# W3 weight-tile loads moved from the gpsimd queue to the sync queue, with their own completion signalling

A Trainium2 kernel in raw Bass, reviewed for correctness before it was run.

## The reference

~~~python
import numpy as np
import jax
import jax.numpy as jnp
def _softmax(x, axis=-1):
    return jax.nn.softmax(x, axis=axis)
def _gelu(x):
    return jax.nn.gelu(x, approximate=True)
def _silu(x):
    return jax.nn.silu(x)
def _sigmoid(x):
    return jax.nn.sigmoid(x)
def _layernorm(x, axis=-1, eps=1e-05):
    m = jnp.mean(x, axis=axis, keepdims=True)
    v = jnp.var(x, axis=axis, keepdims=True)
    return (x - m) / jnp.sqrt(v + eps)
def _scatter_add(tgt, idx, src, axis=0):
    return tgt.at[idx].add(src)
def _segment_sum(src, seg, n):
    return jax.ops.segment_sum(src, seg, n)
kernel_name = 'mk_adaln_ffn_d2_seqx_r8_23f270'
def setup_inputs(seed: int=0):
    np.random.seed(seed)
    _w = jnp.asarray
    def _rec_inputs():
        import jax
        import jax.numpy as jnp
        _rk = jax.random.key(seed)
        x = -0.0002919 + 1 * jax.random.normal(jax.random.fold_in(_rk, 1), (2, 512, 128), jnp.float32)
        _lenS = 512 - jax.random.randint(jax.random.fold_in(_rk, 7), (2,), 0, max(1, 512 // 4) + 1, jnp.int32)
        _lenS2 = 512 - jax.random.randint(jax.random.fold_in(_rk, 8), (2,), 0, max(1, 512 // 4) + 1, jnp.int32)
        cond_1024 = 0.0061147 + 1.02565 * jax.random.normal(jax.random.fold_in(_rk, 11), (2, 128), jnp.float32)
        _validS = jnp.arange(512)[None, :] < _lenS[:, None]
        _validS2 = jnp.arange(512)[None, :] < _lenS2[:, None]
        _causal = jnp.tril(jnp.ones((512, 512), dtype=bool))
        mask_Bx1x1xS_ff0 = jnp.where(jnp.ones((2, 1, 1, 512), dtype=bool), 0.0, -1000000000.0).astype(jnp.float32)
        return (x, cond_1024, mask_Bx1x1xS_ff0)
    x, cond_1024, mask_Bx1x1xS_ff0 = _rec_inputs()
    def _L0_cond_setup():
        import jax, jax.numpy as jnp
        import numpy as np
        EMBED = 128
        HEADS = 16
        HDIM = EMBED // HEADS
        MASK_OUT = -10000.0
        def _split_heads(t):
            B, T, _ = t.shape
            return t.reshape(B, T, HEADS, HDIM).transpose(0, 2, 1, 3)
        key = jax.random.key(seed)
        ks = jax.random.split(key, 12)
        B, S = (4, 1023)
        scale = 0.02
        return {'word_hidden_states': jax.random.normal(ks[0], (B, S, EMBED), jnp.float32), 'image_hidden_states': jax.random.normal(ks[1], (B, EMBED), jnp.float32), 'attention_mask': jnp.zeros((B, 1, 1, S), jnp.float32), 'c_attn_w': jax.random.normal(ks[2], (EMBED, 3 * EMBED), jnp.float32) * scale, 'c_attn_b': jnp.zeros((3 * EMBED,), jnp.float32), 'c_proj_w': jax.random.normal(ks[3], (EMBED, EMBED), jnp.float32) * scale, 'c_proj_b': jnp.zeros((EMBED,), jnp.float32), 'uk_w': jax.random.normal(ks[4], (EMBED, EMBED), jnp.float32) * scale, 'uk_b': jnp.zeros((EMBED,), jnp.float32), 'uv_w': jax.random.normal(ks[5], (EMBED, EMBED), jnp.float32) * scale, 'uv_b': jnp.zeros((EMBED,), jnp.float32)}
    _L0_cond_all = _L0_cond_setup()
    _L0_cond_in = {k: v for k, v in _L0_cond_all.items() if k in ('c_attn_w', 'c_attn_b', 'c_proj_w', 'c_proj_b', 'uk_w', 'uk_b', 'uv_w', 'uv_b')}
    del _L0_cond_all
    def _L0_ffn_setup():
        import jax, jax.numpy as jnp
        import numpy as np
        D_MODEL = 128
        D_HIDDEN = 512
        NUM_EXPERT = 8
        TOP_K = 2
        B, N = (1, 1024)
        def _expert_mlp(x, W1, b1, W2, b2, W3, b3):
            h = jax.nn.gelu(jnp.einsum('bnd,dh->bnh', x, W1) + b1, approximate=False)
            h = jax.nn.gelu(jnp.einsum('bnh,hk->bnk', h, W2) + b2, approximate=False)
            return jnp.einsum('bnh,hd->bnd', h, W3) + b3
        key = jax.random.key(seed)
        ks = jax.random.split(key, 8)
        s1 = 1.0 / np.sqrt(D_MODEL)
        s2 = 1.0 / np.sqrt(D_HIDDEN)
        return {'x': jax.random.normal(ks[0], (B, N, D_MODEL), jnp.float32), 'expert_tokens': jax.random.normal(ks[1], (NUM_EXPERT, D_MODEL), jnp.float32), 'W1': jax.random.normal(ks[2], (NUM_EXPERT, D_MODEL, D_HIDDEN), jnp.float32) * s1, 'b1': jnp.zeros((NUM_EXPERT, D_HIDDEN), jnp.float32), 'W2': jax.random.normal(ks[3], (NUM_EXPERT, D_HIDDEN, D_HIDDEN), jnp.float32) * s2, 'b2': jnp.zeros((NUM_EXPERT, D_HIDDEN), jnp.float32), 'W3': jax.random.normal(ks[4], (NUM_EXPERT, D_HIDDEN, D_MODEL), jnp.float32) * s2, 'b3': jnp.zeros((NUM_EXPERT, D_MODEL), jnp.float32)}
    _L0_ffn_all = _L0_ffn_setup()
    _L0_ffn_in = {k: v for k, v in _L0_ffn_all.items() if k in ('expert_tokens', 'W1', 'b1', 'W2', 'b2', 'W3', 'b3')}
    del _L0_ffn_all
    def _L1_cond_setup():
        import jax, jax.numpy as jnp
        import numpy as np
        import math
        IN_F = 128
        OUT_F = 128
        B = 16
        L = 512
        key = jax.random.key(seed)
        k1, k2, k3 = jax.random.split(key, 3)
        Efou = jax.random.normal(k1, (B, L, IN_F), dtype=jnp.float32)
        y = jax.random.normal(k2, (B, IN_F), dtype=jnp.float32)
        weight = jax.random.normal(k3, (1, OUT_F, IN_F, 1), dtype=jnp.float32)
        return {'Efou': Efou, 'y': y, 'weight': weight}
    _L1_cond_all = _L1_cond_setup()
    _L1_cond_in = {k: v for k, v in _L1_cond_all.items() if k in ('weight',)}
    del _L1_cond_all
    def _L1_ffn_setup():
        import jax, jax.numpy as jnp
        import numpy as np
        N_EXP = 8
        TOP_K = 2
        CAPACITY_FACTOR = 1.25
        key = jax.random.key(seed)
        ks = jax.random.split(key, 5)
        B, T, D = (4, 128, 128)
        H = 4 * D
        E = N_EXP
        x = jax.random.normal(ks[0], (B, T, D), jnp.float32)
        gate_w = jax.random.normal(ks[1], (D, E), jnp.float32) * 0.02
        c_fc = jax.random.normal(ks[2], (E, D, H), jnp.float32) * 0.02
        fc_bias = jnp.zeros((E, 1, H), jnp.float32)
        c_proj = jax.random.normal(ks[3], (E, H, D), jnp.float32) * 0.02
        proj_bias = jnp.zeros((E, 1, D), jnp.float32)
        return dict(x=x, gate_w=gate_w, c_fc=c_fc, fc_bias=fc_bias, c_proj=c_proj, proj_bias=proj_bias)
    _L1_ffn_all = _L1_ffn_setup()
    _L1_ffn_in = {k: v for k, v in _L1_ffn_all.items() if k in ('gate_w', 'c_fc', 'fc_bias', 'c_proj', 'proj_bias')}
    del _L1_ffn_all
    return {'x': x, 'cond_1024': cond_1024, 'mask_Bx1x1xS_ff0': mask_Bx1x1xS_ff0, 'L0_cond_c_attn_w': _L0_cond_in['c_attn_w'], 'L0_cond_c_attn_b': _L0_cond_in['c_attn_b'], 'L0_cond_c_proj_w': _L0_cond_in['c_proj_w'], 'L0_cond_c_proj_b': _L0_cond_in['c_proj_b'], 'L0_cond_uk_w': _L0_cond_in['uk_w'], 'L0_cond_uk_b': _L0_cond_in['uk_b'], 'L0_cond_uv_w': _L0_cond_in['uv_w'], 'L0_cond_uv_b': _L0_cond_in['uv_b'], 'L0_ffn_expert_tokens': _L0_ffn_in['expert_tokens'], 'L0_ffn_W1': _L0_ffn_in['W1'], 'L0_ffn_b1': _L0_ffn_in['b1'], 'L0_ffn_W2': _L0_ffn_in['W2'], 'L0_ffn_b2': _L0_ffn_in['b2'], 'L0_ffn_W3': _L0_ffn_in['W3'], 'L0_ffn_b3': _L0_ffn_in['b3'], 'L1_cond_weight': _L1_cond_in['weight'], 'L1_ffn_gate_w': _L1_ffn_in['gate_w'], 'L1_ffn_c_fc': _L1_ffn_in['c_fc'], 'L1_ffn_fc_bias': _L1_ffn_in['fc_bias'], 'L1_ffn_c_proj': _L1_ffn_in['c_proj'], 'L1_ffn_proj_bias': _L1_ffn_in['proj_bias']}
def reference(x, cond_1024, mask_Bx1x1xS_ff0, L0_cond_c_attn_w, L0_cond_c_attn_b, L0_cond_c_proj_w, L0_cond_c_proj_b, L0_cond_uk_w, L0_cond_uk_b, L0_cond_uv_w, L0_cond_uv_b, L0_ffn_expert_tokens, L0_ffn_W1, L0_ffn_b1, L0_ffn_W2, L0_ffn_b2, L0_ffn_W3, L0_ffn_b3, L1_cond_weight, L1_ffn_gate_w, L1_ffn_c_fc, L1_ffn_fc_bias, L1_ffn_c_proj, L1_ffn_proj_bias):
    import jax
    import jax.numpy as jnp
    def _L0_cond_ref(word_hidden_states, image_hidden_states, attention_mask, c_attn_w, c_attn_b, c_proj_w, c_proj_b, uk_w, uk_b, uv_w, uv_b):
        import jax, jax.numpy as jnp
        import numpy as np
        EMBED = 128
        HEADS = 16
        HDIM = EMBED // HEADS
        MASK_OUT = -10000.0
        def _split_heads(t):
            B, T, _ = t.shape
            return t.reshape(B, T, HEADS, HDIM).transpose(0, 2, 1, 3)
        B, S, _ = word_hidden_states.shape
        qkv = word_hidden_states @ c_attn_w + c_attn_b
        q_word, k_word, v_word = jnp.split(qkv, 3, axis=-1)
        img = image_hidden_states[:, None, :]
        k_img = img @ uk_w.T + uk_b
        v_img = img @ uv_w.T + uv_b
        k = jnp.concatenate([k_img, k_word], axis=1)
        v = jnp.concatenate([v_img, v_word], axis=1)
        q = _split_heads(q_word)
        k = _split_heads(k)
        v = _split_heads(v)
        scores = jnp.einsum('bhqd,bhkd->bhqk', q, k) / jnp.sqrt(jnp.float32(HDIM))
        qi = jnp.arange(S)[:, None]
        kj = jnp.arange(S + 1)[None, :]
        causal = kj <= qi + 1
        scores = jnp.where(causal[None, None], scores, jnp.float32(MASK_OUT))
        zero_col = jnp.zeros(attention_mask.shape[:-1] + (1,), attention_mask.dtype)
        mask = jnp.concatenate([zero_col, attention_mask], axis=-1)
        scores = scores + mask
        attn = jax.nn.softmax(scores, axis=-1)
        out = jnp.einsum('bhqk,bhkd->bhqd', attn, v)
        out = out.transpose(0, 2, 1, 3).reshape(B, S, EMBED)
        out = out @ c_proj_w + c_proj_b
        return out
    def _L0_ffn_ref(x, expert_tokens, W1, b1, W2, b2, W3, b3):
        import jax, jax.numpy as jnp
        import numpy as np
        D_MODEL = 128
        D_HIDDEN = 512
        NUM_EXPERT = 8
        TOP_K = 2
        B, N = (1, 1024)
        def _expert_mlp(x, W1, b1, W2, b2, W3, b3):
            h = jax.nn.gelu(jnp.einsum('bnd,dh->bnh', x, W1) + b1, approximate=False)
            h = jax.nn.gelu(jnp.einsum('bnh,hk->bnk', h, W2) + b2, approximate=False)
            return jnp.einsum('bnh,hd->bnd', h, W3) + b3
        scores = jnp.einsum('bnd,ed->bne', x, expert_tokens)
        _, topk_idx = jax.lax.top_k(scores, TOP_K)
        outputs = jnp.zeros_like(x)
        num_expert = W1.shape[0]
        for i in range(num_expert):
            w = jnp.mean((topk_idx == i).astype(x.dtype), axis=-1, keepdims=True)
            y = _expert_mlp(x, W1[i], b1[i], W2[i], b2[i], W3[i], b3[i])
            outputs = outputs + y * w
        return outputs
    def _L1_cond_ref(Efou, y, weight):
        import jax, jax.numpy as jnp
        import numpy as np
        import math
        IN_F = 128
        OUT_F = 128
        B = 16
        L = 512
        b, img_size, in_f = Efou.shape
        out_f = weight.shape[1]
        scale = 1.0 / math.sqrt(in_f)
        w = scale * weight[:, :, :, 0] * y[:, None, :]
        dnorm = jax.lax.rsqrt(jnp.sum(w * w, axis=2, keepdims=True) + 1e-08)
        w = w * dnorm
        E = Efou.reshape(b, in_f, img_size)
        x = jnp.einsum('boi,bil->bol', w, E)
        return x.reshape(b, img_size, out_f)
    def _L1_ffn_ref(x, gate_w, c_fc, fc_bias, c_proj, proj_bias):
        import jax, jax.numpy as jnp
        import numpy as np
        N_EXP = 8
        TOP_K = 2
        CAPACITY_FACTOR = 1.25
        B, T, D = x.shape
        n = B * T
        E, k = (N_EXP, TOP_K)
        cap = int(CAPACITY_FACTOR * n * k / E)
        xt = x.reshape(n, D)
        logits = xt @ gate_w
        top_logits, top_idx = jax.lax.top_k(logits, k)
        masked = jnp.full_like(logits, -jnp.inf)
        masked = masked.at[jnp.arange(n)[:, None], top_idx].set(top_logits)
        router_probs = jax.nn.softmax(masked, axis=-1)
        exp_mask = jax.nn.one_hot(top_idx, E, dtype=jnp.int32)
        exp_mask = jnp.transpose(exp_mask, (1, 0, 2))
        exp_rank = jnp.cumsum(exp_mask.reshape(k * n, E), axis=0) - 1
        exp_rank = exp_rank.reshape(k, n, E)
        exp_mask = exp_mask * (exp_rank < cap).astype(jnp.int32)
        used_capacity = jnp.sum(exp_mask, axis=(0, 1))
        exp_rank = jnp.sum(exp_mask * exp_rank, axis=-1)
        exp_weights = exp_mask.astype(x.dtype) * router_probs[None]
        rank_oh = jax.nn.one_hot(exp_rank, cap, dtype=x.dtype)
        cb_weight = jnp.einsum('kne,knc->nec', exp_weights, rank_oh)
        sec_mask = (cb_weight != 0).astype(x.dtype)
        exp_batches = jnp.einsum('nec,nd->ecd', sec_mask, xt)
        h = jnp.einsum('ecd,edh->ech', exp_batches, c_fc) + fc_bias
        h = jax.nn.gelu(h, approximate=False)
        exp_out = jnp.einsum('ech,ehd->ecd', h, c_proj) + proj_bias
        out = jnp.einsum('nec,ecd->nd', cb_weight, exp_out)
        return out.reshape(B, T, D)
    x = x + _L0_ffn_ref(_L0_cond_ref(x, cond_1024, mask_Bx1x1xS_ff0, L0_cond_c_attn_w, L0_cond_c_attn_b, L0_cond_c_proj_w, L0_cond_c_proj_b, L0_cond_uk_w, L0_cond_uk_b, L0_cond_uv_w, L0_cond_uv_b), L0_ffn_expert_tokens, L0_ffn_W1, L0_ffn_b1, L0_ffn_W2, L0_ffn_b2, L0_ffn_W3, L0_ffn_b3)
    x = x + _L1_ffn_ref(_L1_cond_ref(x, cond_1024, L1_cond_weight), L1_ffn_gate_w, L1_ffn_c_fc, L1_ffn_fc_bias, L1_ffn_c_proj, L1_ffn_proj_bias)
    return x
_drawn_inputs = setup_inputs
def setup_inputs(seed=0):
    import zlib
    import numpy as np
    out = dict(_drawn_inputs(seed))
    spreads = {'L0_cond_c_attn_b': (0.0, 0.615),
     'L0_cond_c_proj_b': (0.0, 0.1),
     'L0_cond_uk_b': (0.0, 0.8),
     'L0_cond_uv_b': (0.0, 0.8),
     'L0_ffn_b1': (0.0, 0.358),
     'L0_ffn_b2': (0.0, 0.1),
     'L0_ffn_b3': (0.0, 0.1),
     'L1_ffn_fc_bias': (0.0, 0.47),
     'L1_ffn_proj_bias': (0.0, 0.1)}
    factors = {'L0_cond_c_attn_w': 2.936, 'L0_cond_uk_w': 8.0, 'L0_cond_uv_w': 5.741, 'L0_ffn_W1': 2.865}
    for name, (base, spread) in spreads.items():
        noise = np.random.default_rng([zlib.crc32(name.encode()), seed]).standard_normal(out[name].shape)
        drawn = base * np.exp(spread * noise) if base else spread * noise
        out[name] = jnp.asarray(drawn.astype(out[name].dtype))
    for name, factor in factors.items():
        out[name] = (out[name] * factor).astype(out[name].dtype)
    return out
~~~

## The kernel before

This version passed the check below.

Parts that the change does not touch are left out, as marked.

~~~python
from contextlib import ExitStack
import concourse.bass as bass
from concourse import mybir
ALU = mybir.AluOpType
ACT = mybir.ActivationFunctionType
F32 = mybir.dt.float32
BF16 = mybir.dt.bfloat16
F16 = mybir.dt.float16
I32 = mybir.dt.int32
U32 = mybir.dt.uint32
AX_X = mybir.AxisListType.X
P = 128
B, S, D = 2, 512, 128
R = S // P
H, HD = 16, 8
G = 4
NG = H // G
KC = S // P
E = 8
HID = 512
HC = HID // P
SM_SCALE = float(HD) ** -0.5
MASKED = -30000.0
Q_PART = (0, 0, 0, 1, 1, 2)
K_PART = (0, 1, 2, 0, 1, 0)
ROWS = len(Q_PART) * HD
MASK_ROW = 64
MAX_ROW = 96
SLOTS = 4
ONES2 = 1.0 + 16256 / 2 ** 23
IMG = 32
LEAD = 7
GATHERED = 3
SLOTS0 = B * S
NB = (2 * B * S + E * (P - 1) + LEAD) // P
NSTORED = NB - 2
CAP = int(1.25 * B * S * 2 / E)
CT = -(-CAP // P)
LAST = CAP - (CT - 1) * P
CLEAR_RUN = 4
N_CLEAR0 = 4
N_ZERO0 = N_CLEAR0 + 2
N_CLEAR = 2
IN_UP = 16.0
W_UP = 128.0
DOWN = 1.0 / (IN_UP * W_UP)
PRODUCTS = ((0, 0), (0, 1), (1, 0))
W_TILES = HC * HC + 2 * HC
PAIRS = E // 2
W3_FIRST = HC + (PAIRS - 1) * HC
LAST_PAIR = W3_FIRST + HC
W_RING = 4
CHUNKS = E * CAP // P
PER_PAIR = CHUNKS // PAIRS
assert CHUNKS * P == E * CAP and PER_PAIR * PAIRS == CHUNKS and E * CAP % (2 * P) == 0
DROPPED = 4 * CHUNKS * P
EARLY = 4
SPLIT_AT = 6
# ... lines 59 to 61 left out
N_ROWS = ROW_IMG + B
# ... lines 63 to 68 left out
UNITS = score_units()
NU = len(UNITS)
P_RING = 8
O_RING = 6
LAG = 2
def build(nc, x, cond, mask, attn_w, attn_b, proj_w, proj_b, uk_w, uk_b, uv_w, uv_b,
          et, W1, b1, W2, b2, W3, b3, l1w, gate_w, c_fc, fc_b, c_proj, pr_b, out):
    ctx = ExitStack()
    with ctx:
        def dram(name, shape, dt):
            return nc.dram_tensor(name, shape, dt).ap()
        def sem(name):
            return ctx.enter_context(nc.semaphore(name))
# ... lines 82 to 88 left out
        def sb(name, shape, dt=F32, stack=ctx):
            return stack.enter_context(nc.sbuf_tensor(name, shape, dt))
# ... lines 91 to 110 left out
        w1_sb = [[w1_all[q][:, m * E * P:(m + 1) * E * P] for q in range(2)] for m in range(HC)]
        w_ring = [sb(f"w_ring{n}", [P, E * P]) for n in range(W_RING)]
        x_sb = sb("x_sb", [P, B, R, D])
        sent = sb("sent", [P, B, 2, R, D + 1])
# ... lines 115 to 123 left out
        by_place = lambda t: t.rearrange("p (b r n) -> p b r n", b=B, r=R)
        place_no = by_place(w_ring[0][:, :])
        onehot_back = [by_place(w_ring[1 + n][:, :]) for n in range(2)]
        place_id = sb("place_id", [P, 2, 2])
        iota_e = sb("iota_e", [P, R, E])
# ... lines 129 to 216 left out
            h2 = sb("h2", [P, 2, 2, HID], F16, f0)
            y_sb = sb("y_sb", [P, 2, D], F32, f0)
        tg = sb("tg", [P, (E - EARLY) // 2, PER_PAIR, D])
        tgT = sb("tgT", [P, 2, 2, CAP], F16)
        hT = sb("hT", [P, 2, 2, HC, CAP], F16)
        z_sb = [w1_all[n // 3][:, :].bitcast(F32)[:, n % 3 * PER_PAIR * D:(n % 3 + 1) * PER_PAIR * D]
                .rearrange("p (c d) -> p c d", c=PER_PAIR) for n in range(PAIRS)]
        within16 = w_ring[0][:, :].bitcast(F16)[:, 0:2 * B * R * P].rearrange("p (n w) -> p n w", w=P)
        chunk16 = w_ring[1][:, :].bitcast(F16)[:, 0:2 * B * R * CHUNKS].rearrange("p (n c) -> p n c", c=CHUNKS)
        def own_chunks(e):
            first = 0 if e % 2 == 0 else CAP // P
            last = CT - 1 if e % 2 == 0 else 0
            return [(first + t, 0, P, t * P) if e % 2 == 0 else (first + t, 0, P, t * P - (P - LAST))
                    for t in range(CT) if t != last] + [
                    (first + last, 0 if e % 2 == 0 else P - LAST, LAST if e % 2 == 0 else P,
                     last * P)]
        spare = w_ring[3][:, :].bitcast(F16).rearrange("p (s q n) -> p s q n", s=2, q=2)
        def halves(raw, e, n):
            at = spare[:, n] if e == 0 else raw[:, e - 1].bitcast(F16).rearrange("p (q n) -> p q n", q=2)
            return [at[:, q, :] for q in range(2)]
        cp_flat = cp_sb[:, :, :, :].rearrange("p e c d -> p e (c d)")
        l1_raw = (fc_sb[:, :, :], cp_flat)
        fc16, cp16 = ([[halves(raw, e, n)[q] for e in range(E)] for q in range(2)] for n, raw in enumerate(l1_raw))
        onehot = [t[:, 0:B * R * CAP].rearrange("p (q n) -> p q n", q=B * R)
                  for t in (w2_sb[2][1], w2_sb[3][1])]
        xc16 = [w2_sb[3][0][:, q * B * R * D:(q + 1) * B * R * D].rearrange("p (b n) -> p b n", b=B)
                for q in range(2)]
        h1_32 = w2_sb[2][0][:, :].bitcast(F32)[:, 0:HC * CAP].rearrange("p (c n) -> p c n", c=HC)
        def sems(names):
            return [sem(n) for n in names.split()]
        (x_in, rows_in, wqkv_in, uk_in, cond_in, mask_in, misc_in, b3_in, w_hi, w_lo, prb_in,
         zero_out, zero0_out) = sems(
            "x_in rows_in wqkv_in uk_in cond_in mask_in misc_in b3_in w_hi w_lo prb_in "
            "zero_out zero0_out")
        w_in = [sem(f"w_in{n}") for n in range(W_RING)]
        l1w_in = [sem(f"l1w_in{n}") for n in range(PAIRS)]
        pool_step, dve_step, act_step, ident_ready, consts, zeroed = sems(
            "pool_step dve_step act_step ident_ready consts zeroed")
        (xT_done, xT_ready, cols_done, cols_ready, img_done, qkv_done, qkv_ready, hi_ready,
         mid_ready, parts_ready, v_done, v_ready, simg_done, simg_ready, vimg_done, vimg_ready,
         var_ready, sqrt_ready, wc_ready, wcT_done, wcT_ready, mask_ready, kbd_ready, vplace_ready) = sems(
            "xT_done xT_ready cols_done cols_ready img_done qkv_done qkv_ready hi_ready "
            "mid_ready parts_ready v_done v_ready simg_done simg_ready vimg_done vimg_ready "
            "var_ready sqrt_ready wc_ready wcT_done wcT_ready mask_ready kbd_ready vplace_ready")
        rows_out = [sem(f"rows_out{n}") for n in range(2 * B)]
        fill_ready, filled, trimmed, masked, wqk_ready, own_ready = sems(
            "fill_ready filled trimmed masked wqk_ready own_ready")
        a_done, a_used, m_parts, s_done, exp_done, cut_ready, pv_done, o_ready, cnt_ready, slot_ready, tab_ready = sems(
            "a_done a_used m_parts s_done exp_done cut_ready pv_done o_ready cnt_ready slot_ready tab_ready")
        tail_done, tail_used, a1_hi, a1_copied = sems("tail_done tail_used a1_hi a1_copied")
        qk_in = [sem(f"qk_in{n}") for n in range(SLOTS)]
        max_in = [sem(f"max_in{n}") for n in range(SLOTS)]
        sent0, tx_done, xgT_ready, mm1_done, gelu1_done, h1_ready, mm2_done, gelu2_done, h2_ready, \
            mm3_done, y_ready = sems(
                "sent0 tx_done xgT_ready mm1_done gelu1_done h1_ready mm2_done gelu2_done h2_ready "
                "mm3_done y_ready")
        hi1_ready, hi2_ready, z_copied, tz_done = sems("hi1_ready hi2_ready z_copied tz_done")
        places, back_marked, back_spread = sems("places back_marked back_spread")
        xg_in = [sem(f"xg_in{n}") for n in range(2)]
        lead_in, marked, id_copied = sems("lead_in marked id_copied")
        y_out = [sem(f"y_out{n}") for n in range(2)]
        back_in = [sem(f"back_in{n}") for n in range(B)]
        x1_ready, xc_done, xc_ready, xcT_done, xcT_ready, lg_done, cnt1_ready, rank1_done, dl_ready, th_ready, \
            xc_out, split_slots, id_done, id1_ready, row1_ready = sems(
                "x1_ready xc_done xc_ready xcT_done xcT_ready lg_done cnt1_ready rank1_done dl_ready th_ready "
                "xc_out split_slots id_done id1_ready row1_ready")
        fc_hi, fc_lo, hid_done, hT_hi = sems("fc_hi fc_lo hid_done hT_hi")
        xc_hi, xc_lo, onehot_ready, early_done, tgT_hi, p_ready, weighted = sems(
            "xc_hi xc_lo onehot_ready early_done tgT_hi p_ready weighted")
        tt_done, tgT_ready, fc_done, hT_ready, z_done, z_ready, r_ready, out_sent = sems(
            "tt_done tgT_ready fc_done hT_ready z_done z_ready r_ready out_sent")
        tg_in = [sem(f"tg_in{n}") for n in range(E - EARLY)]
        z_out = sem("z_out")
        back1_in = [sem(f"back1_in{n}") for n in range(B)]
        def stepper(eng, stepped):
            steps = 0
            def step(ins):
                nonlocal steps
                steps += 1
                ins.then_inc(stepped, 1)
                eng.wait_ge(stepped, steps)
            return step
        groups = B * NG
        def a_pieces(n):
            out = [("score", n, t, hp) for t in range(KC) for hp in range(G // 2)] if n < groups else []
            if 1 <= n <= groups:
                out.insert(4 if n < groups else 0, ("maxT", n - 1))
            return out
        def chunk_units(kc):
            return [k + 1 for k, u in enumerate(UNITS) if u[0] == kc]
        def b_pieces():
            out = [[] for _ in range(groups + 1)]
            for c in range(groups * KC + 1):
                n, kc = divmod(c, KC)
                if c < groups * KC:
                    units = ([0] if kc == 0 else []) + chunk_units(kc)
                    out[n] += [("s", n, k) for k in units]
                if c:
                    out[n] += [("pv", *divmod(c - 1, KC))]
            out[groups - 1] += out.pop()
            return out
# ... lines 318 to 338 left out
        LAST_TAIL = ("early", "tile", "tileT", "project", "route1", "a1", "count1", "total1")
# ... lines 340 to 342 left out
        pair = [ctx.enter_context(nc.psum_tensor(f"pair{n}", [P, 2, 512], F32)) for n in range(2)]
        single = [ctx.enter_context(nc.psum_tensor(f"bank{n}", [P, 512], F32)) for n in range(4, 8)]
        def bank(n):
            return pair[n // 2][:, n % 2, :] if n < 4 else single[n - 4][:, :]
        FC_BANKS = (2, 3, 6, 7)
        TILE_BANKS = (0, 1, 2, 7)
        LAST_O = (7, 3)
        XC_BANKS = ((0, 1), (4, 5))
# ... lines 351 to 361 left out
        def table(eng, row, first, n):
# ... lines 363 to 366 left out
            return values
        def w_tile(n):
            in_pair = lambda t, two: t[:, 2 * two * HID:(2 * two + 2) * HID]
            if n < PAIRS:
                return W1[2 * n:2 * n + 2].rearrange("e p n -> p e n"), [in_pair(t, n) for t in w1_all]
            if W3_FIRST <= n < LAST_PAIR:
                k = n - W3_FIRST
                return W3[:, k * P:(k + 1) * P, :].rearrange("e p n -> p e n"), [t[:, :] for t in w3_sb[k]]
            two, k = (PAIRS - 1, n - LAST_PAIR) if n >= LAST_PAIR else divmod(n - PAIRS, HC)
            return (W2[2 * two:2 * two + 2, k * P:(k + 1) * P, :].rearrange("e p n -> p e n"),
                    [in_pair(t, two) for t in w2_sb[k]])
        def second_ready(two):
            return LAST_PAIR + HC if two == PAIRS - 1 else PAIRS + (two + 1) * HC
        low_at = [2 + (27 * n) // 5 if n < 13 else 73 + 6 * (n - 13) for n in range(W3_FIRST)]
        load_at = [v + 2 + ((v + 2) % (NU + 1) == 0) for v in low_at]
        high_at = [0 if n < PAIRS else v - 7 for n, v in enumerate(low_at)]
        block = ctx.enter_context(nc.Block())
        @block.sync
        def _(sp):
            sp.dma_start(x_sb[:, :, :, :], x.rearrange("b (p r) d -> p b r d", r=R)).then_inc(x_in, 16)
            for at_row, n, src in (
# ... lines 388 to 396 left out
                sp.dma_start(rows_sb[at_row:at_row + n, :], src).then_inc(rows_in, 16)
            for to, source, signal in (
                    (vb_bc[:, :], attn_b[2 * D:3 * D].partition_broadcast(P), cond_in),
                    (mask_sb[:, :], mask.rearrange("b i j s -> (b i j) s"), mask_in),
# ... lines 401 to 404 left out
                    (gate_sb[:, :], gate_w, misc_in)):
                sp.dma_start(to, source).then_inc(signal, 16)
            def store_parts(b):
                for i in range(2):
# ... lines 409 to 421 left out
            def load_mask(b, first, last, signal):
                for m in range(3):
                    sp.dma_start(kr[MASK_ROW + m:MASK_ROW + m + 1, first:last, :, IMG:].rearrange("p s j t -> p (s j) t"),
                                 mpart[b:b + 1, m:m + 1, :].broadcast_to([1, (last - first) * G, S])
                                 ).then_inc(signal, 16)
            def rows_stored(b):
                sp.wait_ge(rows_out[2 * b], 48)
                sp.wait_ge(rows_out[2 * b + 1], 48)
            def load_rows(n):
                b, g = divmod(n, NG)
                if n >= SLOTS:
                    sp.wait_ge(s_done, s_index(n - SLOTS + 1, 0))
                    load_mask(b, n % SLOTS, n % SLOTS + 1, qk_in[n % SLOTS])
                    sp.dma_start(qr[MAX_ROW:MAX_ROW + 3, n % SLOTS],
                                 zero_row[:, :].rearrange("p (o t) -> p o t", o=1).broadcast_to([3, G, S])
                                 ).then_inc(qk_in[n % SLOTS], 16)
                heads = slice(g * G, (g + 1) * G)
                sp.dma_start(qr[0:ROWS, n % SLOTS], q_rows_d[b][:, heads, :]).then_inc(qk_in[n % SLOTS], 16)
                sp.dma_start(kr[0:ROWS, n % SLOTS], k_rows_d[b][:, heads, :]).then_inc(qk_in[n % SLOTS], 16)
            def store_max(n):
                sp.wait_ge(a_used, a_at[("maxT", n)] + 1)
                for m in range(3):
                    sp.dma_start(qr[MAX_ROW + m:MAX_ROW + m + 1, n % SLOTS], mrow[m * G:(m + 1) * G, n % 2, :]
                                 ).then_inc(max_in[n % SLOTS], 16)
            store_parts(0)
            sp.wait_ge(filled, 2)
            sp.wait_ge(trimmed, 1)
            sp.wait_ge(mask_ready, 1)
            load_mask(0, 0, SLOTS, masked)
            rows_stored(0)
            load_rows(0)
            load_rows(1)
            store_parts(1)
            load_rows(2)
            load_rows(3)
            rows_stored(1)
            for n in range(groups):
                store_max(n)
                if 0 < n and n + SLOTS - 1 < groups:
                    load_rows(n + SLOTS - 1)
            def load_block(i, first):
                s = i % 2
                sp.wait_ge(xgT_ready, i - 1)
                sp.dma_start(xg[:, s], x0_d[bass.ds(first, P), :]
                             ).then_inc(xg_in[s], 16)
            def collect(src, signals):
                by_token = src[1:FREE1].rearrange("(k b p r) d -> k b p r d", k=2, b=B, r=R)
                for b in range(B):
                    for k in range(2):
                        sp.dma_start(back[:, k, b], by_token[k, b]).then_inc(signals[b], 16)
            sp.wait_ge(tail_done, tail_at[("tile", KC - 1)])
            sp.dma_start(b3_sb[:, :], b3.rearrange("e d -> (e d)").partition_broadcast(P)).then_inc(b3_in, 16)
            sp.wait_ge(tail_used, tail_at[("total1",)])
            sp.wait_ge(sent0, 16 * B * R * 2)
            for i in range(GATHERED, GATHERED + 2):
                load_block(i, i * SLOTS0)
            for i in range(GATHERED):
                sp.dma_start(xg_lead[:, i, :], x0_d[i * SLOTS0:i * SLOTS0 + P, :]).then_inc(lead_in, 16)
            for i in range(GATHERED + 2, LEAD):
                load_block(i, i * SLOTS0)
            sp.wait_ge(tab_ready, 1)
            for i in range(LEAD, NB):
                load_block(i, *table(mybir.EngineType.SP, 1, i, 1))
            for s in range(2):
                sp.wait_ge(y_out[s], 16 * ((NSTORED - s + 1) // 2))
            collect(y0_d, back_in)
            for b in range(B):
                sp.wait_ge(xc_ready, b + 1)
                sp.dma_start(xc_d[1 + b * S:1 + (b + 1) * S].rearrange("(p r) d -> p r d", r=R),
                             sent[:, b, 0, :, 0:D]).then_inc(xc_out, 16)
            sp.wait_ge(z_out, 16 * CHUNKS)
            collect(y1_d, back1_in)
            for b in range(B):
                sp.wait_ge(r_ready, b + 1)
                sp.dma_start(out[b].rearrange("(p r) d -> p r d", r=R), x_sb[:, b]).then_inc(out_sent, 16)
            sp.wait_ge(out_sent, 16 * B)
        @block.gpsimd
        def _(pool):
            step = stepper(pool, pool_step)
            step(pool.memset(fill[:, :], 0.0))
            step(pool.memset(fill[MASK_ROW:MASK_ROW + 3, 1:2], ONES2))
            pool.memset(fill[MAX_ROW:MAX_ROW + 3, 2:3], ONES2).then_inc(fill_ready, 1)
            pool.wait_ge(fill_ready, 1)
            step(pool.memset(ident[:, :], 0.0))
            pool.affine_select(out=ident[:, :], in_=ident[:, :], compare_op=ALU.not_equal, fill=1.0, base=0,
                               pattern=[[-1, P]], channel_multiplier=1).then_inc(ident_ready, 1)
            for t, v in ((identb, 0.0), (identh, 0.0), (causal_a, 0.0), (tri, 1.0),
                         (onesb, 1.0), (hmask, 1.0)):
                last = pool.memset(t[:, :], v)
            pool.memset(zero_row[:, :], 0.0)
            step(pool.memset(early[:, 0:3], 0.0))
            pool.affine_select(out=identb[:, :], in_=identb[:, :], compare_op=ALU.not_equal, fill=1.0,
                               base=0, pattern=[[-1, P]], channel_multiplier=1)
            pool.affine_select(out=identh[:, :], in_=identh[:, :], compare_op=ALU.not_equal, fill=1.0,
                               base=0, pattern=[[-1, P]], channel_multiplier=1)
            pool.affine_select(out=causal_a[:, :], in_=causal_a[:, :], compare_op=ALU.is_ge, fill=MASKED,
                               base=0, pattern=[[-1, P]], channel_multiplier=1)
            pool.affine_select(out=tri[:, :], in_=tri[:, :], compare_op=ALU.is_ge, fill=0.0, base=-1,
                               pattern=[[1, P]], channel_multiplier=-1)
            step(pool.affine_select(out=hmask[:, :], in_=hmask[:, :], compare_op=ALU.is_ge, fill=0.0,
                                    base=0, pattern=[[-HD, H]], channel_multiplier=1))
# ... lines 523 to 542 left out
            pool.wait_ge(mask_in, 16)
            step(pool.tensor_copy(mpart[:, 0, :], mask_sb[:, :]))
            step(pool.tensor_tensor(mres[:, :], mask_sb[:, :], mpart[:, 0, :], ALU.subtract))
            step(pool.tensor_copy(mpart[:, 1, :], mres[:, :]))
            pool.tensor_tensor(mpart[:, 2, :], mres[:, :], mpart[:, 1, :], ALU.subtract).then_inc(mask_ready, 1)
            pool.wait_ge(filled, 2)
            pool.memset(kr[MAX_ROW:MAX_ROW + 3, :, :, 1:IMG], 0.0).then_inc(trimmed, 1)
            def load_weights(n):
                if n >= W_RING:
                    pool.wait_ge(w_lo, n - W_RING + 1)
                source = w_tile(n)[0]
                pool.dma_start(w_ring[n % W_RING][:, :].rearrange("p (e n) -> p e n", e=source.shape[1]), source
                               ).then_inc(w_in[n % W_RING], 16)
            pool.wait_ge(qk_in[1], 32)
            for n in range(W_RING):
                load_weights(n)
            x0_clear = x0_d[0:E * SLOTS0].rearrange("(h p n w) c -> h p n (w c)", h=N_CLEAR0, p=P, w=CLEAR_RUN)
            run = CLEAR_RUN * (2 * D + 2)
            def cut(n, k):
                v, w = s_index(n, k), p_index(n, k)
                kc, heads, _ = UNITS[k - 1]
                width = S - kc * P
                probs = p_ring[:, w % P_RING, 0:heads * width].rearrange("p (h t) -> p h t", h=heads)[:, :, 0:P]
                pool.wait_ge(exp_done, v + 1)
                pool.affine_select(out=probs, in_=probs, compare_op=ALU.is_ge, fill=0.0, base=0,
                                   pattern=[[0, heads], [1, P]], channel_multiplier=-1).then_inc(cut_ready, 1)
            for piece in schedule:
                if piece[0] != "s" or piece[2] == 0:
                    continue
                _, n, k = piece
                for tile in range(W_RING, W3_FIRST):
                    if load_at[tile - W_RING] == s_index(n, k):
                        load_weights(tile)
                        if tile < W_RING + N_CLEAR0:
                            pool.dma_start(x0_clear[tile - W_RING], zeros[:, 0:run].rearrange("p (o c) -> p o c", o=1)
                                           .broadcast_to([P, x0_clear.shape[2], run])).then_inc(zero0_out, 16)
                        if tile == W_RING + N_CLEAR0:
                            y0_clear = y0_d[1:FREE1].rearrange("(p n w) d -> p n (w d)", p=P, n=2)
                            _, runs, width = y0_clear.shape
                            pool.dma_start(y0_clear, zeros[:, 0:2 * width].bitcast(F32)
                                           .rearrange("p (o c) -> p o c", o=1).broadcast_to([P, runs, width])
                                           ).then_inc(zero0_out, 16)
                            pool.dma_start(x0_d[E * SLOTS0:, :], zeros[:, 0:2 * D + 2]).then_inc(zero0_out, 16)
                cut(n, k)
            def dispatch(b, k, slots, dst, signal):
                for r in range(R):
                    row = sent[:, b, k, r, :]
                    pool.indirect_dma_start(
                        dst, bass.IndirectOffsetOnAxis(ap=slots[:, k, b, r:r + 1], axis=0),
                        row.bitcast(F16) if dst is x0_d else row, None).then_inc(signal, 16)
            for n in range(W3_FIRST, LAST_PAIR):
                load_weights(n)
            pool.wait_ge(zero_out, 16 * N_CLEAR)
            pool.wait_ge(zero0_out, 16 * N_ZERO0)
            pool.wait_ge(slot_ready, 1)
            for k in range(2):
                dispatch(0, k, slot0, x0_d, sent0)
            load_weights(LAST_PAIR)
            pool.wait_ge(tail_used, tail_at[("a1",)])
            pool.tensor_copy(sent[:, B - 1, 1].bitcast(F16)[:, :, 0:2 * D],
                             sent[:, B - 1, 0].bitcast(F16)[:, :, 0:2 * D]).then_inc(a1_copied, 1)
            pool.wait_ge(a1_copied, 1)
            pool.wait_ge(slot_ready, 2)
            for k in range(2):
                if k:
                    pool.wait_ge(sent0, 16 * 3 * R)
                dispatch(1, k, slot0, x0_d, sent0)
            load_weights(LAST_PAIR + 1)
            for i in range(NB):
                if i + LAST_PAIR + 2 < W_TILES:
                    load_weights(i + LAST_PAIR + 2)
                if 2 <= i < 2 + PAIRS:
                    two = slice(2 * (i - 2), 2 * (i - 2) + 2)
                    pool.dma_start(fc_sb[:, two, :], c_fc[two].rearrange("e p n -> p e n")
                                   ).then_inc(l1w_in[i - 2], 16)
                    pool.dma_start(cp_sb[:, two], c_proj[two].rearrange("e (c p) n -> p e c n", p=P)
                                   ).then_inc(l1w_in[i - 2], 16)
                if i == LEAD + E // 2 + 1:
                    pool.iota(token_id[:, :, :, :], [[B * S, 2], [S, B], [1, R]], base=1, channel_multiplier=R,
                              **any_f)
                    pool.iota(chunk_no[:, :], [[1, CHUNKS]], base=0, channel_multiplier=0, **any_f)
                    pool.iota(free_row[:, :], [[P, CHUNKS]], base=FREE1, channel_multiplier=1, **any_f
                              ).then_inc(consts, 1)
                if i == LEAD + E // 2:
                    pool.dma_start(prb_sb[:, :, :].rearrange("p e d -> p (e d)"),
                                   pr_b.rearrange("e o d -> (e o d)").partition_broadcast(P)
                                   ).then_inc(prb_in, 16)
                if i == LEAD + E // 2 + 1:
                    pool.wait_ge(w_lo, W_TILES)
                    pool.iota(place_no, [[S, B], [1, R], [R, P]], base=1, channel_multiplier=0, **any_f
                              ).then_inc(places, 1)
                if i >= NSTORED:
                    continue
                if i:
                    pool.wait_ge(y_out[(i - 1) % 2], 16 * ((i - 1) // 2 + 1))
                if i == 0:
                    pool.wait_ge(lead_in, 16 * GATHERED)
                pool.wait_ge(y_ready, i + 1)
                ids = id_now[:, i % 2:i % 2 + 1] if i >= GATHERED - 1 else xg_lead[:, i, 2 * D:].bitcast(I32)
                pool.indirect_dma_start(
                    y0_d, bass.IndirectOffsetOnAxis(ap=ids, axis=0),
                    y_sb[:, i % 2, :], None).then_inc(y_out[i % 2], 16)
# ... lines 645 to 657 left out
                for c in range(first, CT - 1 if e % 2 == 0 else PER_PAIR):
                    j = e // 2 * PER_PAIR + c
                    pool.indirect_dma_start(
                        y1_d, bass.IndirectOffsetOnAxis(ap=id1[:, j:j + 1], axis=0),
                        z_sb[e // 2][:, c, :], None).then_inc(z_out, 16)
            gather_rows(EARLY)
            pool.wait_ge(tg_in[0], 16 * CT)
            gather_rows(EARLY + 1)
            scatter_rows(0)
            for e in range(EARLY + 2, E):
                gather_rows(e)
                scatter_rows(e - EARLY - 1)
            for e in range(E - EARLY - 1, E):
                scatter_rows(e)
        @block.scalar
        def _(act):
            act.dma_start(wqkv[:, :], attn_w).then_inc(wqkv_in, 16)
            act.dma_start(uk_sb, uk_w).then_inc(uk_in, 16)
            act.dma_start(uv_sb, uv_w).then_inc(uk_in, 16)
            act.wait_ge(fill_ready, 1)
            for t, col in ((qr, 1), (kr, 2)):
                flat = t[:, :, :, :].rearrange("p s j t -> p (s j t)").bitcast(F32)
                act.activation(flat, fill[:, 0:1].broadcast_to([P, flat.shape[1]]), ACT.Identity,
                               bias=fill[:, col:col + 1]).then_inc(filled, 1)
                if col == 1:
                    act.wait_ge(wqkv_in, 16)
                    act.copy(wqk[:, :, :].rearrange("p i (d h) -> p i d h", h=H),
                             wqkv[:, 0:2 * D].rearrange("p (i h d) -> p i d h", i=2, d=HD)).then_inc(wqk_ready, 1)
                    act.wait_ge(rows_in, 16 * 9)
                    own = slice(ROW_QK, ROW_UK + 1)
                    act.copy(rows_own[own, :].rearrange("p (d h) -> p d h", h=H), by_dim(rows_sb[own, :])
                             ).then_inc(own_ready, 1)
            y1_clear = y1_d[1:FREE1].rearrange("(p n w) d -> p n (w d)", p=P, n=2)
            act.wait_ge(zeroed, 1)
            act.wait_ge(x_in, 16)
            _, runs, width = y1_clear.shape
            act.dma_start(y1_clear, zeros[:, 0:2 * width].bitcast(F32).rearrange("p (o c) -> p o c", o=1)
                          .broadcast_to([P, runs, width])).then_inc(zero_out, 16)
            act.dma_start(xc_d[0:1], zeros[0:1, 0:2 * D].bitcast(F32)).then_inc(zero_out, 16)
            for n in range(2 * B):
                b, i = divmod(n, 2)
                w = IMG + S if i else S
                src = k32[:, b, :] if i else q32[:, b, :]
                act.wait_ge(qkv_ready, n + 1)
                act.copy(part[:, n, 0, 0:w], src).then_inc(hi_ready, 1)
                act.wait_ge(mid_ready, n + 1)
                act.copy(part[:, n, 1, 0:w], res[:, i, 0:w]).then_inc(act_step, 1)
            act.wait_ge(var_ready, 1)
            act.activation(nrm[:, :, 2], nrm[:, :, 1], ACT.Sqrt).then_inc(sqrt_ready, 1)
            def high_part(n):
                act.wait_ge(w_in[n % W_RING], 16 * (n // W_RING + 1))
                act.activation(w_tile(n)[1][0], w_ring[n % W_RING][:, :], ACT.Copy, scale=W_UP).then_inc(w_hi, 1)
            act.wait_ge(ident_ready, 1)
            act.activation(warm[:, 0:1], ident[:, 0:1], ACT.Exp)
            act.wait_ge(parts_ready, 2 * B)
            for piece in schedule:
                if piece[0] != "s":
                    continue
                _, n, k = piece
                v = s_index(n, k)
                for tile in range(W3_FIRST):
                    if high_at[tile] == v:
                        high_part(tile)
                act.wait_ge(s_done, v + 1)
                if k == 0:
                    if n >= 2:
                        act.wait_ge(pv_done, (n - 2) * KC + 1)
                    act.activation(pimg[:, n % 2, :], bank(4 + v % 3), ACT.Exp).then_inc(exp_done, 1)
                    continue
                w = p_index(n, k)
                if w >= P_RING:
                    act.wait_ge(pv_done, chunk_of(w - P_RING) + 1)
                kc, heads, _ = UNITS[k - 1]
                width = heads * (S - kc * P)
                act.activation(p_ring[:, w % P_RING, 0:width], bank(4 + v % 3)[:, 0:width], ACT.Exp
                               ).then_inc(exp_done, 1)
            act.wait_ge(pv_done, groups * KC)
            high_part(W3_FIRST)
            act.wait_ge(tail_done, tail_at[("a1",)])
            act.activation(sent[:, B - 1, 0].bitcast(F16)[:, :, 0:D], bank(0).rearrange("p (r d) -> p r d", r=R),
                           ACT.Copy, scale=IN_UP).then_inc(a1_hi, 1)
            for n in range(W3_FIRST + 1, LAST_PAIR):
                high_part(n)
            def hidden_units(i, e, got, to, bias_row, done):
                for c in range(HC):
                    ins = act.activation(to[:, c * P:(c + 1) * P], got[:, c * P:(c + 1) * P], ACT.Gelu,
                                         bias=cols[:, bass.ds(e * HC + (bias_row + c), 1)], scale=DOWN)
                ins.then_inc(done, 1)
            def gelu1(i, e):
                s = i % 2
                act.wait_ge(mm1_done, i + 1)
                if i >= 1:
                    act.wait_ge(h1_ready, i)
                hidden_units(i, e, bank(1 + s), h32[:, 0], ROW_B1, gelu1_done)
            def gelu2(i, e):
                s = i % 2
                act.wait_ge(tz_done, i + 1)
                if i >= 1:
                    act.wait_ge(h2_ready, i)
                hidden_units(i, e, bank(4), h32[:, 1], ROW_B2, gelu2_done)
            def high_weights(n):
                e, half = divmod(n, 2)
                act.wait_ge(l1w_in[e // 2], 32)
                if e == 0:
                    act.wait_ge(w_lo, W_TILES)
                else:
                    act.wait_ge(fc_lo, n - 1)
                act.activation((fc16, cp16)[half][0][e], l1_raw[half][:, e], ACT.Copy, scale=W_UP
                               ).then_inc(fc_hi, 1)
            act.activation(warm[:, 1:2], ident[:, 0:1], ACT.Gelu)
            high_part(LAST_PAIR)
            act.wait_ge(a_used, len(a_order))
            gelu1(0, 0)
            gelu1(1, 1)
            of = list(range(LEAD))
            for i in range(NB):
# ... lines 774 to 783 left out
                if SPLIT_AT <= i < SPLIT_AT + 2 * E:
                    high_weights(i - SPLIT_AT)
                if i + LAST_PAIR + 1 < W_TILES:
                    high_part(i + LAST_PAIR + 1)
            for b in range(B):
                act.wait_ge(xcT_done, b + 1)
# ... lines 790 to 828 left out
        def _(pe):
# ... lines 830 to 1105 left out
            gather_x(1)
            pe.wait_ge(w_lo, PAIRS)
            first_layer(0, 0)
            gather_x(2)
            first_layer(1, 1)
            of = list(range(LEAD))
            for i in range(NB):
                if i < LEAD and i % 2 == 0:
                    pe.wait_ge(w_lo, second_ready(i // 2))
                second_layer(i, of[i])
                if i + 3 < NB and i + 3 >= len(of):
# ... lines 1117 to 1123 left out
                if i == 1:
                    pe.wait_ge(w_lo, LAST_PAIR)
                    third_layer(0, of[0])
                    transpose_x(GATHERED)
# ... lines 1128 to 1241 left out
        def _(dve):
# ... lines 1243 to 1334 left out
            def low_part(n):
                if n == W3_FIRST - 1:
                    dve.wait_ge(zero_out, 16 * N_CLEAR)
                    dve.wait_ge(zero0_out, 16 * N_ZERO0)
                dve.wait_ge(w_hi, n + 1)
                _, (hi, lo) = w_tile(n)
                dve.scalar_tensor_tensor(out=lo, in0=w_ring[n % W_RING][:, :], scalar=W_UP, in1=hi,
                                         op0=ALU.mult, op1=ALU.subtract).then_inc(w_lo, 1)
            def maxima(n, first, last):
                b, g = divmod(n, NG)
# ... lines 1345 to 1387 left out
            def last_tail(kind, first=0, last=0):
# ... lines 1389 to 1405 left out
                elif kind == "route1":
                    low_part(W3_FIRST)
                    dve.wait_ge(tail_done, tail_at[("route1",)])
                    copy(lg[:, b].rearrange("p r e -> p (r e)"), bank(5)[:, 0:R * E]).then_inc(tail_used, 1)
# ... lines 1410 to 1596 left out
            copy_lead(1)
            low_part(W3_FIRST + 1)
            split_1(0)
            copy_lead(2)
            low_part(W3_FIRST + 2)
            split_1(1)
            low_part(W3_FIRST + 3)
            dve.wait_ge(b3_in, 16)
            of = list(range(LEAD))
            for i in range(NB):
# ... lines 1607 to 1615 left out
                if i == 1:
# ... lines 1617 to 1620 left out
                    copy_x(GATHERED + 1)
                    low_part(LAST_PAIR)
                    continue
                if 2 <= i < NB - 3:
# ... lines 1625 to 1630 left out
                if i == 2:
                    block_table()
                if i >= 3 and i - 2 + LAST_PAIR < W_TILES:
                    low_part(i - 2 + LAST_PAIR)
                if SPLIT_AT <= i < SPLIT_AT + 2 * E:
                    low_weights(i - SPLIT_AT)
# ... lines 1637 to 1782 left out
_INS = ['x', 'cond_1024', 'mask_Bx1x1xS_ff0', 'L0_cond_c_attn_w', 'L0_cond_c_attn_b', 'L0_cond_c_proj_w',
# ... lines 1784 to 1787 left out
_OUTS = [((B, S, D), 'float32')]
def kernel(**inputs):
# ... lines 1790 to 1795 left out
    for name in _INS:
        a = _np.ascontiguousarray(inputs[name])
        arrays[f"in_{name}_dram"] = a
        args.append(nc.dram_tensor(f"in_{name}_dram", a.shape, _mybir.dt.from_np(a.dtype), kind="ExternalInput").ap())
    for i, (shape, dtype) in enumerate(_OUTS):
        dt = _mybir.dt.from_np(_np.dtype(dtype))
        args.append(nc.dram_tensor(f"out_{i}_dram", shape, dt, kind="ExternalOutput").ap())
# ... lines 1803 to 1806 left out
~~~

## The change

The four W3 tiles are now loaded by the sync engine once it has finished feeding attention. The gpsimd engine can then go straight from its last causal cut to dispatching the first batch's rows, without stopping for ring slots to become free. A new semaphore, `w3_in`, reports these loads to the scalar engine. `high_part` waits on it for the W3 tiles, and its count on the per-slot `w_in` semaphores is lowered by one use for the tiles that come after them.

~~~diff
--- before.py
+++ after.py
@@ -263,8 +263,9 @@
             "fill_ready filled trimmed masked wqk_ready own_ready")
         a_done, a_used, m_parts, s_done, exp_done, cut_ready, pv_done, o_ready, cnt_ready, slot_ready, tab_ready = sems(
             "a_done a_used m_parts s_done exp_done cut_ready pv_done o_ready cnt_ready slot_ready tab_ready")
         tail_done, tail_used, a1_hi, a1_copied = sems("tail_done tail_used a1_hi a1_copied")
+        w3_in = sem("w3_in")
         qk_in = [sem(f"qk_in{n}") for n in range(SLOTS)]
         max_in = [sem(f"max_in{n}") for n in range(SLOTS)]
         sent0, tx_done, xgT_ready, mm1_done, gelu1_done, h1_ready, mm2_done, gelu2_done, h2_ready, \
             mm3_done, y_ready = sems(
@@ -468,8 +469,13 @@
                 by_token = src[1:FREE1].rearrange("(k b p r) d -> k b p r d", k=2, b=B, r=R)
                 for b in range(B):
                     for k in range(2):
                         sp.dma_start(back[:, k, b], by_token[k, b]).then_inc(signals[b], 16)
+            for n in range(W3_FIRST, LAST_PAIR):
+                sp.wait_ge(w_lo, n - W_RING + 1)
+                source = w_tile(n)[0]
+                sp.dma_start(w_ring[n % W_RING][:, :].rearrange("p (e n) -> p e n", e=source.shape[1]), source
+                             ).then_inc(w3_in, 16)
             sp.wait_ge(tail_done, tail_at[("tile", KC - 1)])
             sp.dma_start(b3_sb[:, :], b3.rearrange("e d -> (e d)").partition_broadcast(P)).then_inc(b3_in, 16)
             sp.wait_ge(tail_used, tail_at[("total1",)])
             sp.wait_ge(sent0, 16 * B * R * 2)
@@ -589,10 +595,8 @@
                     row = sent[:, b, k, r, :]
                     pool.indirect_dma_start(
                         dst, bass.IndirectOffsetOnAxis(ap=slots[:, k, b, r:r + 1], axis=0),
                         row.bitcast(F16) if dst is x0_d else row, None).then_inc(signal, 16)
-            for n in range(W3_FIRST, LAST_PAIR):
-                load_weights(n)
             pool.wait_ge(zero_out, 16 * N_CLEAR)
             pool.wait_ge(zero0_out, 16 * N_ZERO0)
             pool.wait_ge(slot_ready, 1)
             for k in range(2):
@@ -704,9 +708,12 @@
                 act.copy(part[:, n, 1, 0:w], res[:, i, 0:w]).then_inc(act_step, 1)
             act.wait_ge(var_ready, 1)
             act.activation(nrm[:, :, 2], nrm[:, :, 1], ACT.Sqrt).then_inc(sqrt_ready, 1)
             def high_part(n):
-                act.wait_ge(w_in[n % W_RING], 16 * (n // W_RING + 1))
+                if W3_FIRST <= n < LAST_PAIR:
+                    act.wait_ge(w3_in, 16 * (n - W3_FIRST + 1))
+                else:
+                    act.wait_ge(w_in[n % W_RING], 16 * (n // W_RING + (n < W3_FIRST)))
                 act.activation(w_tile(n)[1][0], w_ring[n % W_RING][:, :], ACT.Copy, scale=W_UP).then_inc(w_hi, 1)
             act.wait_ge(ident_ready, 1)
             act.activation(warm[:, 0:1], ident[:, 0:1], ACT.Exp)
             act.wait_ge(parts_ready, 2 * B)
~~~

## The check

The check is the build for the chip, then a run in the instruction-level simulator with its race detector on. The run must end, and the outputs must be finite and agree with the reference within bounds. The ways it can end:

A. it passes
B. a data race: two accesses to the same memory (SBUF, PSUM or DRAM) that nothing orders, a PSUM bank conflict among them
C. a semaphore race: a wait that different increments can meet, or an increment or clear that is not ordered with a wait and can change what the wait sees
D. deadlock or hang: instructions wait on each other for ever, whether the build finds the cycle, the simulator stops, or the run times out
E. NaN or inf turns up in an output or on the way
F. wrong values: finite, but they differ from the reference by more than the check allows
G. a read of memory that was never written or still holds another tile's data, or an access out of bounds
H. the build refuses the kernel: no space, an operand or instruction that the hardware rules do not allow, or a check of the builder such as low-precision accumulation
I. the chip stops the program with an error

## The review, before the run

**Numbers.** `HC = 4` and `PAIRS = 4` give `W3_FIRST = 16`, `LAST_PAIR = 20` and `W_TILES = 24`. The moved loads are tiles 16 to 19, which fill ring slots 0 to 3 once each.

**Counts on `w_in`.** Each slot is loaded by gpsimd four times for tiles 0 to 15, reaching 64. It is loaded once more for tiles 20 to 23, reaching 80. `16 * (n // W_RING + (n < W3_FIRST))` gives 16 to 64 for the first sixteen tiles and `16 * 5 = 80` for the last four. This is correct, and each slot's loads are serialised by `w_lo`.

**Reuse of the ring slots.** The sync engine waits `sp.wait_ge(w_lo, n - W_RING + 1)`, that is 13, 14, 15 and 16. `low_part(n - 4)` is the last reader of the slot and itself waits on `w_hi`, so the scalar read is covered too. The gpsimd load of tile 20 waits for `w_lo >= 17`, which is `low_part(16)`. Slot reuse is safe if each W3 load is truly complete before its reader starts.

**Counts on `w3_in`.** Four DMAs add 16 each. `high_part` waits `act.wait_ge(w3_in, 16 * (n - W3_FIRST + 1))`, so 16, 32, 48 and 64. The total is right, and the last wait is satisfied only when all four have landed. The first three are partial counts, so they need the DMAs to be ordered.

**Does anything order the four DMAs?** The only thing between two issues is the next `w_lo` wait. `w_lo >= 14` comes from `low_part(13)`, which depends on tile 13 and not on the load of tile 16. The waits for 15 and 16 are no different. `low_part(16)`, the first step that depends on a W3 load, raises `w_lo` to 17, and the sync loop never waits for that. All four loads can be in flight on one semaphore.

The timing makes overlap plausible. The low parts of tiles 12 to 15 fall at score indices 66, 73, 79 and 85. The sync engine reaches the loop only after its last `store_max`, so the early waits may already be met and the loads go out back to back.

`high_part(16)` waits for 16, but increments from tiles 17 to 19 can supply part of that count while tile 16 is unfinished. In the Trainium skill, "DMA: Bandwidth & Descriptors" says that completion is not FIFO per issuing engine and that in-flight transfers sharing a semaphore can satisfy each other's waits. It asks for one semaphore per in-flight slot.

The old code had this property through `w_in[n % W_RING]`. Neighbouring code keeps it with `qk_in[n % SLOTS]`, `max_in`, `tg_in` and `xg_in`. Shared semaphores such as `zero0_out`, `lead_in` and `z_out` are waited on for their full total. `w3_in` breaks this pattern and deserves the least trust.

If the checker judged only memory accesses, the same hole would show as an unordered pair: the DMA into `w_ring[0]` against the scalar read in `high_part(16)`. Values would probably still be right in simulated time, because the scalar engine first waits for `pv_done` to finish.

**Deadlock.** `w_lo >= 16` needs `low_part(15)`, which waits for `zero_out` and `zero0_out`. These come from scalar and gpsimd DMAs that do not depend on later sync work. All `load_rows` and `store_max` calls precede the new loop, so attention is not starved. `b3_in` is consumed later. No cycle was found.

**Gpsimd after the removal.** It still waits for `zero_out`, `zero0_out` and `slot_ready` before `dispatch(0, ...)`. None of those accesses uses the weight ring.

**Shapes and build.** The source view and destination are unchanged. The transfer is plain fp32 with 512-byte runs, about 64 descriptors per engine, which the sync queue can carry. One extra semaphore leaves the visible total near 150. `w_tile` is defined before the block. Numerics are untouched.

Chances: A 8%, B 9%, C 78%, D 2%, E 0.5%, F 1%, G 0.5%, H 0.5%, I 0.5%.

Forecast: C

## The result

The version failed with a semaphore race.

~~~text
SemaphoreRace: Activation (I-1281) waits for semaphore $176 w3_in >= 16, which can be met by SP (I-172) (incremented it to 16) and also by SP (I-178) (incremented it to 64): on hardware the wait may pass after either.
~~~

## The repair

A later version passed the same check. Against the failing version:

~~~diff
--- before.py
+++ after.py
@@ -704,19 +704,19 @@
                 src = k32[:, b, :] if i else q32[:, b, :]
                 act.wait_ge(qkv_ready, n + 1)
                 act.copy(part[:, n, 0, 0:w], src).then_inc(hi_ready, 1)
                 act.wait_ge(mid_ready, n + 1)
                 act.copy(part[:, n, 1, 0:w], res[:, i, 0:w]).then_inc(act_step, 1)
             act.wait_ge(var_ready, 1)
             act.activation(nrm[:, :, 2], nrm[:, :, 1], ACT.Sqrt).then_inc(sqrt_ready, 1)
             def high_part(n):
                 if W3_FIRST <= n < LAST_PAIR:
-                    act.wait_ge(w3_in, 16 * (n - W3_FIRST + 1))
+                    act.wait_ge(w3_in, 16 * HC)
                 else:
                     act.wait_ge(w_in[n % W_RING], 16 * (n // W_RING + (n < W3_FIRST)))
                 act.activation(w_tile(n)[1][0], w_ring[n % W_RING][:, :], ACT.Copy, scale=W_UP).then_inc(w_hi, 1)
             act.wait_ge(ident_ready, 1)
             act.activation(warm[:, 0:1], ident[:, 0:1], ACT.Exp)
             act.wait_ge(parts_ready, 2 * B)
             for piece in schedule:
                 if piece[0] != "s":
                     continue
@@ -733,24 +733,23 @@
                     continue
                 w = p_index(n, k)
                 if w >= P_RING:
                     act.wait_ge(pv_done, chunk_of(w - P_RING) + 1)
                 kc, heads, _ = UNITS[k - 1]
                 width = heads * (S - kc * P)
                 act.activation(p_ring[:, w % P_RING, 0:width], bank(4 + v % 3)[:, 0:width], ACT.Exp
                                ).then_inc(exp_done, 1)
             act.wait_ge(pv_done, groups * KC)
-            high_part(W3_FIRST)
+            for n in range(W3_FIRST, LAST_PAIR):
+                high_part(n)
             act.wait_ge(tail_done, tail_at[("a1",)])
             act.activation(sent[:, B - 1, 0].bitcast(F16)[:, :, 0:D], bank(0).rearrange("p (r d) -> p r d", r=R),
                            ACT.Copy, scale=IN_UP).then_inc(a1_hi, 1)
-            for n in range(W3_FIRST + 1, LAST_PAIR):
-                high_part(n)
             def hidden_units(i, e, got, to, bias_row, done):
                 for c in range(HC):
                     ins = act.activation(to[:, c * P:(c + 1) * P], got[:, c * P:(c + 1) * P], ACT.Gelu,
                                          bias=cols[:, bass.ds(e * HC + (bias_row + c), 1)], scale=DOWN)
                 ins.then_inc(done, 1)
             def gelu1(i, e):
                 s = i % 2
                 act.wait_ge(mm1_done, i + 1)
                 if i >= 1:
~~~

## Which parts matter

Each of these was run through the same check:

- only the part of the repair at lines 713 to 713 (from `act.wait_ge(w3_in, 16 * (n - W3_FIRST + 1))`) of the failing version: passed the check
- only the part of the repair at lines 742 to 742 (from `high_part(W3_FIRST)`) of the failing version: failed with a semaphore race, as before
- only the part of the repair at lines 746 to 747 (from `for n in range(W3_FIRST + 1, LAST_PAIR):`) of the failing version: failed with a semaphore race, as before

## Why

**The fault.** The change reports four loads on one semaphore and waits for partial counts of it. The sync engine issues them in `for n in range(W3_FIRST, LAST_PAIR):`, each with `.then_inc(w3_in, 16)`. With `HC = 4` and `PAIRS = 4`, `W3_FIRST` is 16 and `LAST_PAIR` is 20, so tiles 16 to 19 add 16 each, 64 in all.

The reader waits `act.wait_ge(w3_in, 16 * (n - W3_FIRST + 1))`, that is 16, 32, 48 and 64. Only the call `high_part(W3_FIRST)` gives 16, so the wait in the message is the one for tile 16.

**Why nothing orders the increments.** Between two issues the sync engine waits only `sp.wait_ge(w_lo, n - W_RING + 1)`: 13, 14, 15 and 16. Those counts come from `low_part(12)` to `low_part(15)`, which need no W3 data.

The first step that depends on tile 16 is `high_part(16)`. It raises `w_hi` to 17, which lets `low_part(16)` raise `w_lo` to 17. The sync loop never waits for 17, so no load in the loop has to wait for another load of the loop to land.

The simulated run reached 16 by I-172 and 64 by I-178. Each of the four trips emits a wait and a DMA. A distance of six therefore fits the first and the fourth DMA of the loop. The tool says the wait "may pass after either". The count 16 does not say which tile has landed, yet the scalar engine reads `w_ring[0]` on the strength of it.

**What the repair does.** The wait becomes `act.wait_ge(w3_in, 16 * HC)`, which is 64 and the total of all four loads. No three of them can reach it, so passing it means every tile is in its slot. This is a cure: the read of each slot now follows the completion of that slot's own load.

It introduces no cycle. The sync engine's last W3 load waits for `w_lo >= 16`, which is `low_part(15)`, and that does not depend on `high_part(16)`.

The runs of parts agree. Line 713 alone passed the check.

**What has nothing to do with it.** The repair also moves `high_part` for tiles 17 to 19 ahead of the wait for `tail_at[("a1",)]`, by editing line 742 and deleting lines 746 to 747. Each of these edits alone failed with the semaphore race, as before, because the partial wait was still there.

Taken singly they are not complete kernels either. Line 742 alone splits tiles 17 to 19 twice, and lines 746 to 747 alone never split them. The race was still what the tool reported. Together they change only where the scalar engine does this work; any gain in time is not shown.

**Other repair (not run).** One semaphore per W3 tile, each waited for at 16, would also tie every wait to its own load. It would let tile 16 start before tile 19 has landed, at the price of three more semaphores.

**Not settled.** The message names only the wait for 16. The waits for 32 and 48 have the same form, but no run reports on them. Whether the four loads overlapped in simulated time is not shown, nor whether the failing version's values would have been right.

## On a chip

Yes, it can do harm: the wait for 16 can pass on increments from later tiles while part of tile 16 is missing, so `high_part(16)` would split leftover bytes in `w_ring[0]` into the W3 high part. This rests on the Trainium skill page "DMA: Bandwidth & Descriptors", which says completion is not FIFO per issuing engine and reports stale reads on trn2 when DMAs in flight shared a semaphore. How often it would happen in this kernel is not shown.

## The review in hindsight

The review named both the cause and the letter. The step that decided it was to ask what separates two issues of the sync loop and to put numbers on it: the loop waits for `w_lo` at 13 to 16, while "`low_part(16)`, the first step that depends on a W3 load, raises `w_lo` to 17, and the sync loop never waits for that". Strictly, `high_part(16)` is the first step that depends on a W3 load, but it raises `w_hi`, not `w_lo`, so the conclusion stands. This ruled out the tempting reading that the `w_lo` waits serialise the loads. They guard reuse of a slot and say nothing about the completion of a W3 load.

It also checked that the total of 64 was right and still treated 16, 32 and 48 as unsafe. The comparison with `w_in[n % W_RING]` showed what had been lost: the old code kept one semaphore per slot, with at most one load in flight on each.

It weighed a memory race as the alternative report and gave it a small chance, which was reasonable, since the same missing order underlies both. Its remark that values would probably be right in simulated time remains untested.

## What to carry to other kernels

When DMA loads move from per-slot semaphores to a shared one, list which loads can be in flight together and what each wait count proves. A partial count shows that the loads it is meant to count have landed only if no later load on that semaphore can be issued before they have. Otherwise wait for the full total, which passed here, or keep one semaphore per slot in flight, as the skill page advises. A wait that frees a destination buffer does not by itself order the completions of loads in flight into the other buffers.
